# A change to a kernel

A Trainium2 kernel in raw Bass. Each change is traced through the code before it is run; then its result is given, and at the end why.

## The inputs

From the reference program:

~~~python
kernel_name = 'mk_dlrm_tower_d1_rec_r8_764e8f'
~~~

The reference program's inputs, by name, type and shape:

~~~text
r_dense_features: float32 [2048, 128]
ids: int32 [2048, 26]
tbl_0: float32 [12500, 128]
tbl_1: float32 [12500, 128]
tbl_2: float32 [1000, 128]
tbl_3: float32 [1000, 128]
tbl_4: float32 [12500, 128]
tbl_5: float32 [125000, 128]
tbl_6: float32 [1000, 128]
tbl_7: float32 [12500, 128]
tbl_8: float32 [1000, 128]
tbl_9: float32 [1000, 128]
tbl_10: float32 [12500, 128]
tbl_11: float32 [12500, 128]
tbl_12: float32 [1000, 128]
tbl_13: float32 [12500, 128]
tbl_14: float32 [1250, 128]
tbl_15: float32 [1000, 128]
tbl_16: float32 [12500, 128]
tbl_17: float32 [1250, 128]
tbl_18: float32 [12500, 128]
tbl_19: float32 [1000, 128]
tbl_20: float32 [1250, 128]
tbl_21: float32 [1250, 128]
tbl_22: float32 [1000, 128]
tbl_23: float32 [1000, 128]
tbl_24: float32 [1000, 128]
tbl_25: float32 [1000, 128]
W_top1: float32 [607, 512]
b_top1: float32 [512]
W_top2: float32 [512, 256]
b_top2: float32 [256]
W_top3: float32 [256, 1]
~~~

## The kernel

This version passes the check below.

~~~python
from contextlib import ExitStack
import concourse.bass as bass
from concourse import mybir
F32 = mybir.dt.float32
F32R = mybir.dt.float32r
F16 = mybir.dt.float16
I32 = mybir.dt.int32
ALU = mybir.AluOpType
ACT = mybir.ActivationFunctionType
P = 128
HOT = (2, 3, 8, 9, 22, 23, 24, 25)
HOT_TABLE = 1000
HOT_ROWS = 8
HOT_P = HOT_TABLE // HOT_ROWS
NF = 26
FEATS = NF + 1
COLD = tuple(f for f in range(NF) if f not in HOT)
ORDER = (0,) + tuple(f + 1 for f in COLD) + tuple(f + 1 for f in HOT)
STEP = FEATS + 1
PER_STEP = 14
PAIR_ROWS = (FEATS - 1) * PER_STEP
def pair_rows():
    number, n = {}, 0
    for a in range(FEATS):
        for b in range(a + 1, FEATS):
            number[a, b] = n
            n += 1
    out, seen = [], set()
    for g in range(FEATS - 1):
        for k in range(1, PER_STEP + 1):
            i, j = divmod(STEP * g + k, FEATS)
            a, b = sorted((ORDER[i], ORDER[j]))
            if a == b or (a, b) in seen:
                out.append(-1)
            else:
                seen.add((a, b))
                out.append(number[a, b])
    assert len(seen) == n
    return out
def dlrm_tower(nc, dense, ids, hot_ids, tables, w_pairs, w_dense, w_dense2, b1, w2, b2, w3, y):
    B, D = dense.shape
    H1, H2 = w2.shape
    TILES = B // P
    UNITS = TILES // 2
    UNIT = 2 * P
    NH, NC = len(HOT), len(COLD)
    M1, M2 = H1 // P, H2 // P
    LAYERS = M1 + M2 + 1
    HOT_PAIRS = NH // 2
    assert D == P
    COLD_RUNS = [list(range(r, min(r + 4, NC + 1))) for r in range(0, NC + 1, 4)]
    RUNS = len(COLD_RUNS)
    assert RUNS == 5
    ROWS = 32
    GROUP = 4
    CHUNKS = 4
    GROUPS = P // GROUP // CHUNKS
    PITCH = P
    WIDE = GROUP * FEATS
    TALL = ROWS * (GROUP - 1) + FEATS
    PQ = -(-PAIR_ROWS // P)
    K1 = PQ + 1
    LAST_ROWS = PAIR_ROWS - (PQ - 1) * P
    ONEHOTS = 3
    def fills(u):
        even, odd = 2 * u, 2 * u + 1
        out = [("cold", even, r) for r in range(3)]
        if u:
            out.append(("z", odd - 2, 0))
        out += [("cold", even, 3), ("cold", even, 4)]
        return out + [("cold", odd, r) for r in range(RUNS)] + [("z", even, 0)]
    FILLS = [fill for u in range(UNITS) for fill in fills(u)] + [("z", TILES - 1, 0)]
    NUMBER = {fill: n for n, fill in enumerate(FILLS)}
    with ExitStack() as ctx:
        def sb(name, shape, dt=F32):
            return ctx.enter_context(nc.sbuf_tensor(name, shape, dt))
        def ps(name, shape, dt=F32):
            return ctx.enter_context(nc.psum_tensor(name, shape, dt))
        def sem(name):
            return ctx.enter_context(nc.semaphore(name))
        idx = sb("idx", [P, TILES, NF], I32)
        hot_idx = sb("hot_idx", [P, B], F16)
        pick = sb("pick", [P, NH, P], F16)
        ident = sb("ident", [P, P])
        row_of = sb("row_of", [HOT_P, HOT_ROWS])
        emb = sb("emb", [P, 2, NC + 1, D])
        xT = sb("xT", [P, 2, P, ROWS])
        with nc.sbuf_tensor("stage", [HOT_P, NH, HOT_ROWS * D], F32) as stage:
            pass
        hot_low = sb("hot_low", [HOT_P, NH, HOT_ROWS * D], F32R)
        hot_high = sb("hot_high", [HOT_P, NH, HOT_ROWS * D], F32R)
        with nc.sbuf_tensor("ones", [P, P], F32) as ones:
            pass
        onehot = [sb(f"onehot{i}", [HOT_P, HOT_ROWS, UNIT], F32R) for i in range(ONEHOTS)]
        zg = [sb(f"zg{a}", [P, FEATS, ROWS]) for a in range(2)]
        zf = sb("zf", [P, ROWS * FEATS])
        zc = sb("zc", [P, PQ * P])
        z_high = sb("z_high", [P, K1, UNIT], F32R)
        z_low = sb("z_low", [P, K1, UNIT], F32R)
        with nc.sbuf_tensor("wz", [P, K1, H1], F32) as wz:
            pass
        wz_low = sb("wz_low", [P, K1, H1], F32R)
        wz_high = sb("wz_high", [P, K1, H1], F32R)
        with nc.sbuf_tensor("w2s", [P, M1, H2], F32) as w2s:
            pass
        w2_low = sb("w2_low", [P, M1, H2], F32R)
        w2_high = sb("w2_high", [P, M1, H2], F32R)
        w3s = sb("w3s", [P, M2])
        b1s = sb("b1s", [P, M1])
        b2s = sb("b2s", [P, M2])
        with nc.sbuf_tensor("wd2", [P, H1], F32) as wd2:
            pass
        h1_high = sb("h1_high", [P, M1, UNIT], F32R)
        with nc.sbuf_tensor("hot_raw", [NH, B], I32) as hot_raw:
            pass
        h1_low = sb("h1_low", [P, M1, UNIT], F32R)
        h1 = sb("h1", [P, 2, UNIT])
        h2 = sb("h2", [P, M2, UNIT])
        y_sb = sb("y_sb", [P, TILES])
        t_ps = ps("t_ps", [P, 4, P])
        l_ps = ps("l_ps", [P, 2, UNIT])
        s_ps = ps("s_ps", [P, 2, UNIT])
        g_ps = [ps(f"g_ps{i}", [P, GROUPS, PITCH]) for i in range(2)]
        h_ps = ps("h_ps", [P, 512])
        idx_landed = sem("idx_landed")
        hot_raw_landed = sem("hot_raw_landed")
        dense_landed = [sem(f"dense_landed{a}") for a in range(2)]
        gathered = [[sem(f"gathered{a}_{r}") for r in range(RUNS)] for a in range(2)]
        table_landed = [sem(f"table_landed{h}") for h in range(NH)]
        w1_landed = sem("w1_landed")
        small_landed = sem("small_landed")
        ones_set = sem("ones_set")
        ident_ready = sem("ident_ready")
        rows_numbered = sem("rows_numbered")
        hot_idx_zero = sem("hot_idx_zero")
        hot_idx_ready = sem("hot_idx_ready")
        pick_ready = sem("pick_ready")
        pads_zero = sem("pads_zero")
        zg_zero = sem("zg_zero")
        wd_summed = sem("wd_summed")
        weights_high = sem("weights_high")
        weights_cut = sem("weights_cut")
        table_high = sem("table_high")
        table_cut = sem("table_cut")
        onehot_ready = sem("onehot_ready")
        spread = sem("spread")
        looked_up = sem("looked_up")
        hot_out = sem("hot_out")
        turned = sem("turned")
        emptied = sem("emptied")
        gram_done = sem("gram_done")
        out_act = sem("out_act")
        out_dve = sem("out_dve")
        z_turned = sem("z_turned")
        z_packed = sem("z_packed")
        z_cut = sem("z_cut")
        dense_high = sem("dense_high")
        dense_cut = sem("dense_cut")
        h_done = sem("h_done")
        h_ready = sem("h_ready")
        h_cut = sem("h_cut")
        y_done = sem("y_done")
        y_copied = sem("y_copied")
        y_stored = sem("y_stored")
        block = ctx.enter_context(nc.Block())
        dense_tiles = dense.rearrange("(p t) d -> p t d", t=TILES)
        def weight_chunk(i):
            if i < K1:
                rows = LAST_ROWS if i == PQ - 1 else P
                return wz_high[0:rows, i, :], wz_low[0:rows, i, :], wz[0:rows, i, :]
            return w2_high[:, i - K1, :], w2_low[:, i - K1, :], w2s[:, i - K1, :]
        def gram_out(t, j, c):
            own = g_ps[c % 2][ROWS * j:ROWS * j + FEATS, :, FEATS * j:FEATS * (j + 1)]
            to = zg[t % 2][ROWS * j:ROWS * j + FEATS, :, GROUPS * c:GROUPS * (c + 1)]
            return to, own.rearrange("r n g -> r g n")
        def dve_parts(t, c):
            return () if t % 2 and c == 0 else (2, 3)
        def dve_chunks(t, c):
            return sum(bool(dve_parts(a, b)) for a in range(t + 1) for b in range(CHUNKS) if (a, b) <= (t, c))
        def hidden_place(u, i):
            if u == UNITS - 1 and i < M1:
                return g_ps[i // 2][:, 4 * (i % 2):4 * (i % 2) + 2, :].rearrange("m a s -> m (a s)")
            return h_ps[:, 0:UNIT]
        @block.sync
        def _(sp):
            sp.dma_start(idx[:], ids.rearrange("(p t) f -> p t f", t=TILES)).then_inc(idx_landed, 16)
            sp.dma_start(hot_raw[:], hot_ids).then_inc(hot_raw_landed, 16)
            def load_dense(t):
                sp.dma_start(emb[:, t % 2, 0, :], dense_tiles[:, t, :]).then_inc(dense_landed[t % 2], 16)
            for h, f in enumerate(HOT):
                sp.dma_start(stage[:, h, :], tables[f].rearrange("(p k) d -> p (k d)", k=HOT_ROWS)
                             ).then_inc(table_landed[h], 16)
                if h == 1:
                    load_dense(0)
                    load_dense(1)
            sp.dma_start(wz[:, 0:PQ - 1, :], w_pairs[0:(PQ - 1) * P, :].rearrange("(q p) n -> p q n", p=P)
                         ).then_inc(w1_landed, 16)
            sp.dma_start(wz[0:LAST_ROWS, PQ - 1, :], w_pairs[(PQ - 1) * P:PAIR_ROWS, :]).then_inc(w1_landed, 16)
            sp.dma_start(wz[:, PQ, :], w_dense).then_inc(w1_landed, 16)
            sp.dma_start(wd2[:], w_dense2).then_inc(w1_landed, 16)
            sp.dma_start(w2s[:], w2.rearrange("(m p) n -> p m n", p=P)).then_inc(small_landed, 16)
            with nc.allow_non_contiguous_dma(reason="a few hundred words, once"):
                sp.dma_start(b1s[:], b1.rearrange("(m p) -> p m", p=P)).then_inc(small_landed, 16)
                sp.dma_start(b2s[:], b2.rearrange("(m p) -> p m", p=P)).then_inc(small_landed, 16)
                sp.dma_start(w3s[:], w3.rearrange("(m p) o -> p (m o)", p=P)).then_inc(small_landed, 16)
            for t in range(2, TILES):
                sp.wait_ge(turned, NUMBER["cold", t - 2, 0] + 1)
                load_dense(t)
            sp.wait_ge(y_copied, UNITS)
            y_rows = y.rearrange("(n j t) o -> j n (t o)", j=GROUP, t=TILES)
            for j in range(GROUP):
                sp.dma_start(y_rows[j], y_sb[ROWS * j:ROWS * (j + 1), :]).then_inc(y_stored, 16)
            sp.wait_ge(y_stored, 16 * GROUP)
        @block.gpsimd
        def _(pool):
            pool.memset(ones[:], 1.0).then_inc(ones_set, 1)
            pool.wait_ge(ones_set, 1)
            pool.affine_select(out=ident[:], in_=ones[:], compare_op=ALU.is_equal, fill=0.0, base=0,
                               pattern=[[-1, P]], channel_multiplier=1).then_inc(ident_ready, 1)
            pool.iota(row_of[:], [[1, HOT_ROWS]], base=0, channel_multiplier=HOT_ROWS,
                      allow_small_or_imprecise_dtypes=True).then_inc(rows_numbered, 1)
            pool.wait_ge(idx_landed, 16)
            for t in range(TILES):
                for r in range(RUNS):
                    if t >= 2:
                        pool.wait_ge(turned, NUMBER["cold", t - 2, r] + 1)
                    for place in COLD_RUNS[r]:
                        if place:
                            f = COLD[place - 1]
                            pool.indirect_dma_start(
                                emb[:, t % 2, place, :], None, tables[f][:, :],
                                bass.IndirectOffsetOnAxis(ap=idx[:, t, f:f + 1], axis=0)
                            ).then_inc(gathered[t % 2][r], 16)
        @block.tensor
        def _(pe):
            def begin(fill):
                n = NUMBER[fill]
                if n:
                    pe.wait_ge(emptied, n)
                    if FILLS[n - 1][0] == "z":
                        pe.wait_ge(z_cut, FILLS[n - 1][1] + 1)
                return t_ps
            def spread_indices(u, c):
                n = HOT_PAIRS * u + c
                if n == 0:
                    pe.wait_ge(hot_idx_ready, 1)
                    pe.wait_ge(pick_ready, 1)
                else:
                    pe.wait_ge(onehot_ready, 2 * n)
                for a in range(2):
                    last = pe.matmul(s_ps[:, a, :], pick[:, 2 * c + a, :], hot_idx[:, UNIT * u:UNIT * (u + 1)],
                                     start=True, stop=True)
                last.then_inc(spread, 1)
            def look_up(u, h):
                if h % 2 == 0 and (u or h):
                    pe.wait_ge(hot_out, HOT_PAIRS * u + h // 2)
                if u == 0:
                    pe.wait_ge(table_cut, h + 1)
                pe.wait_ge(onehot_ready, NH * u + h + 1)
                for part in (hot_low, hot_high):
                    for k in range(HOT_ROWS):
                        last = pe.matmul(l_ps[:, h % 2, :], part[:, h, P * k:P * (k + 1)],
                                         onehot[(NH * u + h) % ONEHOTS][:, k, :],
                                         start=(part is hot_low and k == 0),
                                         stop=(part is hot_high and k == HOT_ROWS - 1))
                last.then_inc(looked_up, 1)
            def turn(t, r):
                bank = begin(("cold", t, r))
                if r == 0:
                    pe.wait_ge(dense_landed[t % 2], 16 * (t // 2 + 1))
                pe.wait_ge(gathered[t % 2][r], 16 * (len(COLD_RUNS[r]) - (r == 0)) * (t // 2 + 1))
                for n, place in enumerate(COLD_RUNS[r]):
                    last = pe.transpose(bank[:, n, :], emb[:, t % 2, place, :], ident[:])
                last.then_inc(turned, 1)
            def gram(t, c):
                n = CHUNKS * t + c
                if c == 0:
                    pe.wait_ge(hot_out, HOT_PAIRS * (t // 2 + 1))
                    pe.wait_ge(emptied, NUMBER["cold", t, RUNS - 1] + 1)
                    if t == 0:
                        pe.wait_ge(pads_zero, 1)
                if n >= 2:
                    pe.wait_ge(out_act, n - 1)
                    pe.wait_ge(out_dve, dve_chunks(*divmod(n - 2, CHUNKS)))
                for i in range(GROUPS):
                    s0 = GROUP * (GROUPS * c + i)
                    four = xT[:, t % 2, s0:s0 + GROUP, :]
                    last = pe.matmul(g_ps[c % 2][0:TALL, i, 0:WIDE], four.rearrange("d s f -> d (s f)")[:, 0:TALL],
                                     four[:, :, 0:FEATS], start=True, stop=True)
                last.then_inc(gram_done, 1)
            def turn_z(t):
                bank = begin(("z", t, 0))
                pe.wait_ge(z_packed, t + 1)
                for q in range(PQ):
                    last = pe.transpose(bank[:, q, :], zc[:, P * q:P * (q + 1)], ident[:])
                last.then_inc(turned, 1)
            def in_parts(out, w_high, w_low, x_high, x_low, start, stop):
                pe.matmul(out, w_low, x_high, start=start, stop=False)
                pe.matmul(out, w_high, x_low, start=False, stop=False)
                return pe.matmul(out, w_high, x_high, start=False, stop=stop)
            def layer(u, i):
                out = hidden_place(u, i)
                if i == 0:
                    pe.wait_ge(z_cut, 2 * u + 2)
                    pe.wait_ge(dense_cut, u + 1)
                    if u == 0:
                        pe.wait_ge(weights_cut, K1 + M1)
                        pe.wait_ge(small_landed, 64)
                    else:
                        pe.wait_ge(y_copied, u)
                elif u < UNITS - 1 or i > M1:
                    pe.wait_ge(h_ready, (LAYERS - 1) * u + i)
                if i < M1:
                    cols = slice(P * i, P * (i + 1))
                    for q in range(K1):
                        rows = LAST_ROWS if q == PQ - 1 else P
                        last = in_parts(out, wz_high[0:rows, q, cols], wz_low[0:rows, q, cols],
                                        z_high[0:rows, q, :], z_low[0:rows, q, :], q == 0, q == K1 - 1)
                    last.then_inc(h_done, 1)
                elif i < M1 + M2:
                    cols = slice(P * (i - M1), P * (i - M1 + 1))
                    pe.wait_ge(h_cut, M1 * (u + 1))
                    for k in range(M1):
                        last = in_parts(out, w2_high[:, k, cols], w2_low[:, k, cols], h1_high[:, k, :],
                                        h1_low[:, k, :], k == 0, k == M1 - 1)
                    last.then_inc(h_done, 1)
                else:
                    pe.wait_ge(h_ready, (LAYERS - 1) * (u + 1))
                    for tile in range(2):
                        for c in range(M2):
                            last = pe.matmul(h_ps[:, tile:tile + 1], h2[:, c, P * tile:P * (tile + 1)],
                                             w3s[:, c:c + 1], start=(c == 0), stop=(c == M2 - 1))
                    last.then_inc(y_done, 1)
            spread_indices(0, 0)
            spread_indices(0, 1)
            pe.wait_ge(ident_ready, 1)
            for u in range(UNITS):
                even, odd = 2 * u, 2 * u + 1
                look_up(u, 0)
                turn(even, 0)
                look_up(u, 1)
                turn(even, 1)
                look_up(u, 2)
                spread_indices(u, 2)
                turn(even, 2)
                if u:
                    turn_z(even - 1)
                look_up(u, 3)
                turn(even, 3)
                if u:
                    layer(u - 1, 0)
                look_up(u, 4)
                spread_indices(u, 3)
                turn(even, 4)
                if u:
                    layer(u - 1, 1)
                look_up(u, 5)
                if u:
                    layer(u - 1, 2)
                turn(odd, 0)
                look_up(u, 6)
                if u:
                    layer(u - 1, 3)
                if u + 1 < UNITS:
                    spread_indices(u + 1, 0)
                look_up(u, 7)
                turn(odd, 1)
                if u:
                    layer(u - 1, 4)
                if u + 1 < UNITS:
                    spread_indices(u + 1, 1)
                gram(even, 0)
                turn(odd, 2)
                if u:
                    layer(u - 1, 5)
                gram(even, 1)
                turn(odd, 3)
                if u:
                    layer(u - 1, 6)
                gram(even, 2)
                turn(odd, 4)
                gram(even, 3)
                gram(odd, 0)
                gram(odd, 1)
                gram(odd, 2)
                turn_z(even)
                gram(odd, 3)
            turn_z(TILES - 1)
            for i in range(LAYERS):
                layer(UNITS - 1, i)
        @block.vector
        def _(dve):
            def one_hot(u, h):
                n = NH * u + h
                if h % 2 == 0:
                    dve.wait_ge(spread, HOT_PAIRS * u + h // 2 + 1)
                if n >= ONEHOTS:
                    dve.wait_ge(looked_up, n - ONEHOTS + 1)
                here = s_ps[0:HOT_P, h % 2, :].unsqueeze(1).to_broadcast([HOT_P, HOT_ROWS, UNIT])
                rows = row_of[:].unsqueeze(2).to_broadcast([HOT_P, HOT_ROWS, UNIT])
                dve.tensor_tensor(onehot[n % ONEHOTS][:], here, rows, ALU.is_equal).then_inc(onehot_ready, 1)
            def cut_table(h):
                dve.wait_ge(table_high, h + 1)
                dve.tensor_tensor(hot_low[:, h, :], stage[:, h, :], hot_high[:, h, :].bitcast(F32),
                                  ALU.subtract).then_inc(table_cut, 1)
            def cut_weights(i):
                high, low, whole = weight_chunk(i)
                dve.wait_ge(weights_high, i + 1)
                dve.tensor_tensor(low, whole, high.bitcast(F32), ALU.subtract).then_inc(weights_cut, 1)
            def copy_gram(t, c):
                if t == 0 and c == 0:
                    dve.wait_ge(zg_zero, 1)
                dve.wait_ge(gram_done, CHUNKS * t + c + 1)
                for j in dve_parts(t, c):
                    last = dve.tensor_copy(*gram_out(t, j, c))
                last.then_inc(out_dve, 1)
            def pack(t):
                dve.wait_ge(out_act, CHUNKS * (t + 1))
                dve.wait_ge(out_dve, dve_chunks(t, CHUNKS - 1))
                dve.transpose(zf[:].rearrange("p (f g) -> p g f", g=FEATS), zg[t % 2][:]).then_inc(z_turned, 1)
                dve.wait_ge(z_turned, t + 1)
                if t:
                    dve.wait_ge(turned, NUMBER["z", t - 1, 0] + 1)
                dve.tensor_copy(zc[:, 0:PAIR_ROWS].rearrange("p (g k) -> p g k", k=PER_STEP),
                                zf[:, 0:STEP * (FEATS - 1)].rearrange("p (g c) -> p g c", c=STEP)[:, :, 1:PER_STEP + 1]
                                ).then_inc(z_packed, 1)
            def cut_z(t):
                half = slice(P * (t % 2), P * (t % 2 + 1))
                dve.wait_ge(emptied, NUMBER["z", t, 0] + 1)
                dve.tensor_tensor(z_low[:, 0:PQ, half], t_ps[:, 0:PQ, :], z_high[:, 0:PQ, half].bitcast(F32),
                                  ALU.subtract).then_inc(z_cut, 1)
            def cut_dense(u):
                dve.wait_ge(dense_high, u + 1)
                dve.tensor_tensor(z_low[:, PQ, :].rearrange("d (a j n) -> d a j n", a=2, j=GROUP),
                                  xT[:, :, :, 0].rearrange("d a (n j) -> d a j n", j=GROUP),
                                  z_high[:, PQ, :].bitcast(F32).rearrange("d (a j n) -> d a j n", a=2, j=GROUP),
                                  ALU.subtract).then_inc(dense_cut, 1)
            def cut_h(u, i):
                dve.wait_ge(h_ready, (LAYERS - 1) * u + i + 1)
                dve.tensor_tensor(h1_low[:, i, :], h1[:, i % 2, :], h1_high[:, i, :].bitcast(F32),
                                  ALU.subtract).then_inc(h_cut, 1)
            dve.memset(hot_idx[:], 0.0).then_inc(hot_idx_zero, 1)
            dve.wait_ge(ident_ready, 1)
            for h in range(NH):
                last = dve.tensor_copy(pick[:, h, :], ident[:, h:h + 1].to_broadcast([P, P]))
            last.then_inc(pick_ready, 1)
            dve.wait_ge(hot_raw_landed, 16)
            dve.wait_ge(hot_idx_zero, 1)
            dve.tensor_copy(hot_idx[0:NH, :], hot_raw[:]).then_inc(hot_idx_ready, 1)
            dve.wait_ge(rows_numbered, 1)
            one_hot(0, 0)
            cut_table(0)
            dve.memset(zc[:, PAIR_ROWS:], 0.0)
            for a in range(2):
                last = dve.memset(xT[:, a, :, FEATS:ROWS], 0.0)
            last.then_inc(pads_zero, 1)
            for a in range(2):
                last = dve.memset(zg[a][:], 0.0)
            last.then_inc(zg_zero, 1)
            for h in range(1, 3):
                one_hot(0, h)
                cut_table(h)
            for u in range(UNITS):
                even, odd = 2 * u, 2 * u + 1
                if u:
                    pack(even - 1)
                one_hot(u, 3)
                if u == 0:
                    cut_table(3)
                one_hot(u, 4)
                if u:
                    cut_z(even - 1)
                else:
                    cut_table(4)
                one_hot(u, 5)
                if u:
                    cut_h(u - 1, 0)
                else:
                    cut_table(5)
                one_hot(u, 6)
                if u:
                    cut_h(u - 1, 1)
                else:
                    cut_table(6)
                one_hot(u, 7)
                if u:
                    cut_h(u - 1, 2)
                else:
                    cut_table(7)
                if u + 1 < UNITS:
                    one_hot(u + 1, 0)
                if u:
                    cut_h(u - 1, 3)
                if u + 1 < UNITS:
                    one_hot(u + 1, 1)
                    one_hot(u + 1, 2)
                copy_gram(even, 0)
                copy_gram(even, 1)
                cut_dense(u)
                copy_gram(even, 2)
                copy_gram(even, 3)
                pack(even)
                copy_gram(odd, 1)
                copy_gram(odd, 2)
                cut_z(even)
                copy_gram(odd, 3)
                if u == 0:
                    dve.wait_ge(w1_landed, 64)
                    dve.tensor_tensor(wz[:, PQ, :], wz[:, PQ, :], wd2[:], ALU.add).then_inc(wd_summed, 1)
                    for i in range(K1 + M1):
                        cut_weights(i)
            pack(TILES - 1)
            cut_z(TILES - 1)
            for i in range(M1):
                cut_h(UNITS - 1, i)
        @block.scalar
        def _(act):
            def table_part(h):
                act.wait_ge(table_landed[h], 16)
                act.copy(hot_high[:, h, :], stage[:, h, :]).then_inc(table_high, 1)
            def weight_part(i):
                high, _, whole = weight_chunk(i)
                act.copy(high, whole).then_inc(weights_high, 1)
            def copy_hot(u, c):
                if c == 0 and u:
                    act.wait_ge(gram_done, CHUNKS * 2 * u)
                act.wait_ge(looked_up, NH * u + 2 * c + 2)
                place = NC + 1 + 2 * c
                act.copy(xT[:, :, :, place:place + 2],
                         l_ps[:].rearrange("d h (a s) -> d a s h", a=2)).then_inc(hot_out, 1)
            def copy_cold(t, r):
                places = COLD_RUNS[r]
                act.wait_ge(turned, NUMBER["cold", t, r] + 1)
                if r == 0 and t >= 2:
                    act.wait_ge(gram_done, CHUNKS * (t - 1))
                    act.wait_ge(dense_cut, t // 2)
                act.copy(xT[:, t % 2, :, places[0]:places[-1] + 1],
                         t_ps[:, 0:len(places), :].rearrange("d f s -> d s f")).then_inc(emptied, 1)
            def copy_gram(t, c):
                if c == 0 and t >= 2:
                    act.wait_ge(z_turned, t - 1)
                if c == 0 and t == 0:
                    act.wait_ge(zg_zero, 1)
                act.wait_ge(gram_done, CHUNKS * t + c + 1)
                for j in range(GROUP - len(dve_parts(t, c))):
                    last = act.copy(*gram_out(t, j, c))
                last.then_inc(out_act, 1)
            def copy_z(t):
                half = slice(P * (t % 2), P * (t % 2 + 1))
                act.wait_ge(turned, NUMBER["z", t, 0] + 1)
                if t >= 2 and t % 2 == 0:
                    act.wait_ge(h_done, (LAYERS - 1) * (t // 2 - 1) + M1)
                act.copy(z_high[:, 0:PQ, half], t_ps[:, 0:PQ, :]).then_inc(emptied, 1)
            def copy_dense(u):
                act.wait_ge(emptied, NUMBER["cold", 2 * u + 1, 0] + 1)
                if u:
                    act.wait_ge(h_done, (LAYERS - 1) * (u - 1) + M1)
                act.copy(z_high[:, PQ, :].rearrange("d (a j n) -> d a j n", a=2, j=GROUP),
                         xT[:, :, :, 0].rearrange("d a (n j) -> d a j n", j=GROUP)).then_inc(dense_high, 1)
            def layer(u, i):
                if i < M1:
                    act.wait_ge(h_done, (LAYERS - 1) * u + i + 1)
                    if i >= 2 or u:
                        act.wait_ge(h_cut, M1 * u + i - 1)
                    act.activation(h1_high[:, i, :], hidden_place(u, i), ACT.Relu, bias=b1s[:, i:i + 1])
                    act.activation(h1[:, i % 2, :], hidden_place(u, i), ACT.Relu,
                                   bias=b1s[:, i:i + 1]).then_inc(h_ready, 1)
                elif i < M1 + M2:
                    act.wait_ge(h_done, (LAYERS - 1) * u + i + 1)
                    act.activation(h2[:, i - M1, :], hidden_place(u, i), ACT.Relu,
                                   bias=b2s[:, i - M1:i - M1 + 1]).then_inc(h_ready, 1)
                else:
                    act.wait_ge(y_done, u + 1)
                    act.copy(y_sb[:, 2 * u:2 * u + 2], h_ps[:, 0:2]).then_inc(y_copied, 1)
            table_part(0)
            table_part(1)
            for u in range(UNITS):
                even, odd = 2 * u, 2 * u + 1
                copy_cold(even, 0)
                if u == 0:
                    table_part(2)
                copy_hot(u, 0)
                copy_cold(even, 1)
                if u == 0:
                    table_part(3)
                copy_cold(even, 2)
                if u:
                    copy_z(even - 1)
                else:
                    table_part(4)
                copy_hot(u, 1)
                copy_cold(even, 3)
                if u == 1:
                    act.wait_ge(small_landed, 64)
                if u:
                    layer(u - 1, 0)
                else:
                    table_part(5)
                copy_cold(even, 4)
                if u:
                    layer(u - 1, 1)
                else:
                    table_part(6)
                copy_hot(u, 2)
                if u:
                    layer(u - 1, 2)
                copy_cold(odd, 0)
                if u:
                    layer(u - 1, 3)
                else:
                    table_part(7)
                copy_hot(u, 3)
                copy_cold(odd, 1)
                if u:
                    layer(u - 1, 4)
                copy_dense(u)
                copy_gram(even, 0)
                copy_cold(odd, 2)
                if u:
                    layer(u - 1, 5)
                copy_gram(even, 1)
                copy_cold(odd, 3)
                if u:
                    layer(u - 1, 6)
                copy_gram(even, 2)
                copy_cold(odd, 4)
                copy_gram(even, 3)
                copy_gram(odd, 0)
                copy_gram(odd, 1)
                copy_gram(odd, 2)
                copy_z(even)
                copy_gram(odd, 3)
                if u == 0:
                    act.wait_ge(wd_summed, 1)
                    act.wait_ge(w1_landed, 64)
                    act.wait_ge(small_landed, 64)
                    for i in range(K1 + M1):
                        weight_part(i)
            copy_z(TILES - 1)
            for i in range(LAYERS):
                layer(UNITS - 1, i)
def kernel(**inputs):
    import numpy as _np
    import concourse.bacc as _bacc
    from concourse import mybir as _mybir
    from concourse.bass_utils import run_bass_kernel_spmd as _run
    nc = _bacc.Bacc("TRN2", target_bir_lowering=False, num_devices=1)
    laid = {name: _np.asarray(value) for name, value in inputs.items()}
    w1 = laid.pop("W_top1")
    ids = laid["ids"]
    B = ids.shape[0]
    D = laid["r_dense_features"].shape[1]
    laid["hot_ids"] = ids.reshape(P, B // P, -1)[:, :, list(HOT)].transpose(2, 1, 0).reshape(len(HOT), B)
    rows = pair_rows()
    pairs = _np.concatenate([w1[D:w1.shape[0] - D], _np.zeros_like(w1[0:1])])
    laid["W_pairs"] = pairs[_np.array(rows)]
    laid["W_dense"] = w1[0:D]
    laid["W_dense2"] = w1[w1.shape[0] - D:]
    arrays, aps = {}, {}
    for name, value in laid.items():
        a = _np.ascontiguousarray(value)
        arrays[f"in_{name}"] = a
        aps[name] = nc.dram_tensor(f"in_{name}", a.shape, _mybir.dt.from_np(a.dtype), kind="ExternalInput").ap()
    y = nc.dram_tensor("out_y", (B, 1), _mybir.dt.float32, kind="ExternalOutput").ap()
    dlrm_tower(nc, aps["r_dense_features"], aps["ids"], aps["hot_ids"], [aps[f"tbl_{f}"] for f in range(NF)],
               aps["W_pairs"], aps["W_dense"], aps["W_dense2"], aps["b_top1"], aps["W_top2"], aps["b_top2"],
               aps["W_top3"], y)
    r = _run(nc, [arrays], core_ids=[0])
    return r.results[0]["out_y"]
~~~

## The check

Each version is built for the chip and then run in the instruction-level simulator with its race detector on. The run must end, and the outputs must be finite and agree with the reference within bounds. A version can fail by a data race, a semaphore race, a deadlock, NaN or inf, wrong values, a read of memory that it has not written, or a refusal by the build. The simulator fills memory that was never written with NaN and refuses most reads of bytes that still belong to an earlier tile.

## Change 1, to the kernel above

~~~diff
--- before.py
+++ after.py
@@ -37,7 +37,7 @@
                 out.append(number[a, b])
     assert len(seen) == n
     return out
-def dlrm_tower(nc, dense, ids, hot_ids, tables, w_pairs, w_dense, w_dense2, b1, w2, b2, w3, y):
+def dlrm_tower(nc, dense, ids, hot_ids, tables, w_pairs, w_dense, w_dense2, w2, small, y):
     B, D = dense.shape
     H1, H2 = w2.shape
     TILES = B // P
@@ -64,10 +64,10 @@
     ONEHOTS = 3
     def fills(u):
         even, odd = 2 * u, 2 * u + 1
-        out = [("cold", even, r) for r in range(3)]
+        out = [("cold", even, 0), ("cold", even, 1)]
         if u:
             out.append(("z", odd - 2, 0))
-        out += [("cold", even, 3), ("cold", even, 4)]
+        out += [("cold", even, r) for r in range(2, RUNS)]
         return out + [("cold", odd, r) for r in range(RUNS)] + [("z", even, 0)]
     FILLS = [fill for u in range(UNITS) for fill in fills(u)] + [("z", TILES - 1, 0)]
     NUMBER = {fill: n for n, fill in enumerate(FILLS)}
@@ -105,9 +105,8 @@
             pass
         w2_low = sb("w2_low", [P, M1, H2], F32R)
         w2_high = sb("w2_high", [P, M1, H2], F32R)
-        w3s = sb("w3s", [P, M2])
-        b1s = sb("b1s", [P, M1])
-        b2s = sb("b2s", [P, M2])
+        small_s = sb("small_s", [P, M1 + 2 * M2])
+        b1s, b2s, w3s = small_s[:, 0:M1], small_s[:, M1:M1 + M2], small_s[:, M1 + M2:]
         with nc.sbuf_tensor("wd2", [P, H1], F32) as wd2:
             pass
         h1_high = sb("h1_high", [P, M1, UNIT], F32R)
@@ -128,6 +127,7 @@
         gathered = [[sem(f"gathered{a}_{r}") for r in range(RUNS)] for a in range(2)]
         table_landed = [sem(f"table_landed{h}") for h in range(NH)]
         w1_landed = sem("w1_landed")
+        w2_landed = sem("w2_landed")
         small_landed = sem("small_landed")
         ones_set = sem("ones_set")
         ident_ready = sem("ident_ready")
@@ -161,7 +161,7 @@
         h_cut = sem("h_cut")
         y_done = sem("y_done")
         y_copied = sem("y_copied")
-        y_stored = sem("y_stored")
+        y_stored = [sem(f"y_stored{a}") for a in range(2)]
         block = ctx.enter_context(nc.Block())
         dense_tiles = dense.rearrange("(p t) d -> p t d", t=TILES)
         def weight_chunk(i):
@@ -174,43 +174,46 @@
             to = zg[t % 2][ROWS * j:ROWS * j + FEATS, :, GROUPS * c:GROUPS * (c + 1)]
             return to, own.rearrange("r n g -> r g n")
         def dve_parts(t, c):
-            return () if t % 2 and c == 0 else (2, 3)
+            return (2, 3) if t % 2 == 0 or t == TILES - 1 else ()
         def dve_chunks(t, c):
             return sum(bool(dve_parts(a, b)) for a in range(t + 1) for b in range(CHUNKS) if (a, b) <= (t, c))
         def hidden_place(u, i):
             if u == UNITS - 1 and i < M1:
                 return g_ps[i // 2][:, 4 * (i % 2):4 * (i % 2) + 2, :].rearrange("m a s -> m (a s)")
             return h_ps[:, 0:UNIT]
+        y_rows = y.rearrange("(n j t) o -> j n (t o)", j=GROUP, t=TILES)
+        def store(queue, j):
+            for i in (j, j + 1):
+                queue.dma_start(y_rows[i], y_sb[ROWS * i:ROWS * (i + 1), :]).then_inc(y_stored[j // 2], 16)
+            queue.wait_ge(y_stored[j // 2], 32)
         @block.sync
         def _(sp):
             sp.dma_start(idx[:], ids.rearrange("(p t) f -> p t f", t=TILES)).then_inc(idx_landed, 16)
             sp.dma_start(hot_raw[:], hot_ids).then_inc(hot_raw_landed, 16)
             def load_dense(t):
                 sp.dma_start(emb[:, t % 2, 0, :], dense_tiles[:, t, :]).then_inc(dense_landed[t % 2], 16)
+            def load_weights():
+                sp.wait_ge(looked_up, NH - 2)
+                sp.dma_start(wz[:, 0:PQ - 1, :], w_pairs[0:(PQ - 1) * P, :].rearrange("(q p) n -> p q n", p=P)
+                             ).then_inc(w1_landed, 16)
+                sp.dma_start(wz[0:LAST_ROWS, PQ - 1, :], w_pairs[(PQ - 1) * P:PAIR_ROWS, :]).then_inc(w1_landed, 16)
+                sp.dma_start(wz[:, PQ, :], w_dense).then_inc(w1_landed, 16)
+                sp.dma_start(wd2[:], w_dense2).then_inc(w1_landed, 16)
+                sp.dma_start(w2s[:], w2.rearrange("(m p) n -> p m n", p=P)).then_inc(w2_landed, 16)
             for h, f in enumerate(HOT):
                 sp.dma_start(stage[:, h, :], tables[f].rearrange("(p k) d -> p (k d)", k=HOT_ROWS)
                              ).then_inc(table_landed[h], 16)
                 if h == 1:
                     load_dense(0)
                     load_dense(1)
-            sp.dma_start(wz[:, 0:PQ - 1, :], w_pairs[0:(PQ - 1) * P, :].rearrange("(q p) n -> p q n", p=P)
-                         ).then_inc(w1_landed, 16)
-            sp.dma_start(wz[0:LAST_ROWS, PQ - 1, :], w_pairs[(PQ - 1) * P:PAIR_ROWS, :]).then_inc(w1_landed, 16)
-            sp.dma_start(wz[:, PQ, :], w_dense).then_inc(w1_landed, 16)
-            sp.dma_start(wd2[:], w_dense2).then_inc(w1_landed, 16)
-            sp.dma_start(w2s[:], w2.rearrange("(m p) n -> p m n", p=P)).then_inc(small_landed, 16)
-            with nc.allow_non_contiguous_dma(reason="a few hundred words, once"):
-                sp.dma_start(b1s[:], b1.rearrange("(m p) -> p m", p=P)).then_inc(small_landed, 16)
-                sp.dma_start(b2s[:], b2.rearrange("(m p) -> p m", p=P)).then_inc(small_landed, 16)
-                sp.dma_start(w3s[:], w3.rearrange("(m p) o -> p (m o)", p=P)).then_inc(small_landed, 16)
+            sp.dma_start(small_s[:], small).then_inc(small_landed, 16)
             for t in range(2, TILES):
                 sp.wait_ge(turned, NUMBER["cold", t - 2, 0] + 1)
                 load_dense(t)
+                if t == 2:
+                    load_weights()
             sp.wait_ge(y_copied, UNITS)
-            y_rows = y.rearrange("(n j t) o -> j n (t o)", j=GROUP, t=TILES)
-            for j in range(GROUP):
-                sp.dma_start(y_rows[j], y_sb[ROWS * j:ROWS * (j + 1), :]).then_inc(y_stored, 16)
-            sp.wait_ge(y_stored, 16 * GROUP)
+            store(sp, 0)
         @block.gpsimd
         def _(pool):
             pool.memset(ones[:], 1.0).then_inc(ones_set, 1)
@@ -219,11 +222,24 @@
                                pattern=[[-1, P]], channel_multiplier=1).then_inc(ident_ready, 1)
             pool.iota(row_of[:], [[1, HOT_ROWS]], base=0, channel_multiplier=HOT_ROWS,
                       allow_small_or_imprecise_dtypes=True).then_inc(rows_numbered, 1)
+            def keep_pace(t, r):
+                u = t // 2
+                if u == 0:
+                    done = (0, 0, 1, 2, 3, 4, 5, 6, 7, 8)[RUNS * t + r]
+                    if done:
+                        pool.wait_ge(looked_up, done)
+                elif t % 2:
+                    pool.wait_ge(looked_up, NH * u + (2, 3, 5, 6, 7)[r])
+                elif r == 0:
+                    pool.wait_ge(looked_up, NH * u)
+                else:
+                    pool.wait_ge(gram_done, 2 * CHUNKS * (u - 1) + (1, 3, 5, 8)[r - 1])
             pool.wait_ge(idx_landed, 16)
             for t in range(TILES):
                 for r in range(RUNS):
                     if t >= 2:
                         pool.wait_ge(turned, NUMBER["cold", t - 2, r] + 1)
+                    keep_pace(t, r)
                     for place in COLD_RUNS[r]:
                         if place:
                             f = COLD[place - 1]
@@ -298,28 +314,33 @@
                 pe.matmul(out, w_low, x_high, start=start, stop=False)
                 pe.matmul(out, w_high, x_low, start=False, stop=False)
                 return pe.matmul(out, w_high, x_high, start=False, stop=stop)
+            def hidden_chunk(u, i, q, start, stop):
+                cols = slice(P * i, P * (i + 1))
+                rows = LAST_ROWS if q == PQ - 1 else P
+                return in_parts(hidden_place(u, i), wz_high[0:rows, q, cols], wz_low[0:rows, q, cols],
+                                z_high[0:rows, q, :], z_low[0:rows, q, :], start, stop)
             def layer(u, i):
                 out = hidden_place(u, i)
+                n = (LAYERS - 1) * u + i
                 if i == 0:
                     pe.wait_ge(z_cut, 2 * u + 2)
                     pe.wait_ge(dense_cut, u + 1)
                     if u == 0:
-                        pe.wait_ge(weights_cut, K1 + M1)
-                        pe.wait_ge(small_landed, 64)
+                        pe.wait_ge(weights_cut, K1)
+                        pe.wait_ge(small_landed, 16)
                     else:
                         pe.wait_ge(y_copied, u)
                 elif u < UNITS - 1 or i > M1:
-                    pe.wait_ge(h_ready, (LAYERS - 1) * u + i)
+                    pe.wait_ge(h_ready, n)
                 if i < M1:
-                    cols = slice(P * i, P * (i + 1))
                     for q in range(K1):
-                        rows = LAST_ROWS if q == PQ - 1 else P
-                        last = in_parts(out, wz_high[0:rows, q, cols], wz_low[0:rows, q, cols],
-                                        z_high[0:rows, q, :], z_low[0:rows, q, :], q == 0, q == K1 - 1)
+                        last = hidden_chunk(u, i, q, q == 0, q == K1 - 1)
                     last.then_inc(h_done, 1)
                 elif i < M1 + M2:
                     cols = slice(P * (i - M1), P * (i - M1 + 1))
                     pe.wait_ge(h_cut, M1 * (u + 1))
+                    if u == 0:
+                        pe.wait_ge(weights_cut, K1 + M1)
                     for k in range(M1):
                         last = in_parts(out, w2_high[:, k, cols], w2_low[:, k, cols], h1_high[:, k, :],
                                         h1_low[:, k, :], k == 0, k == M1 - 1)
@@ -331,6 +352,19 @@
                             last = pe.matmul(h_ps[:, tile:tile + 1], h2[:, c, P * tile:P * (tile + 1)],
                                              w3s[:, c:c + 1], start=(c == 0), stop=(c == M2 - 1))
                     last.then_inc(y_done, 1)
+            def last_first_layer():
+                u = UNITS - 1
+                pe.wait_ge(out_act, CHUNKS * TILES)
+                pe.wait_ge(out_dve, dve_chunks(TILES - 1, CHUNKS - 1))
+                pe.wait_ge(dense_cut, UNITS)
+                for i in range(M1):
+                    hidden_chunk(u, i, PQ, True, False)
+                turn_z(TILES - 1)
+                pe.wait_ge(z_cut, TILES)
+                for i in range(M1):
+                    for q in range(PQ):
+                        last = hidden_chunk(u, i, q, False, q == PQ - 1)
+                    last.then_inc(h_done, 1)
             spread_indices(0, 0)
             spread_indices(0, 1)
             pe.wait_ge(ident_ready, 1)
@@ -339,44 +373,44 @@
                 look_up(u, 0)
                 turn(even, 0)
                 look_up(u, 1)
+                if u >= 2:
+                    layer(u - 2, M1)
                 turn(even, 1)
                 look_up(u, 2)
                 spread_indices(u, 2)
-                turn(even, 2)
                 if u:
                     turn_z(even - 1)
                 look_up(u, 3)
-                turn(even, 3)
-                if u:
-                    layer(u - 1, 0)
+                if u >= 2:
+                    layer(u - 2, M1 + 1)
+                turn(even, 2)
                 look_up(u, 4)
                 spread_indices(u, 3)
+                if u >= 2:
+                    layer(u - 2, M1 + M2)
+                look_up(u, 5)
+                turn(even, 3)
+                if u:
+                    layer(u - 1, 0)
+                look_up(u, 6)
                 turn(even, 4)
-                if u:
-                    layer(u - 1, 1)
-                look_up(u, 5)
-                if u:
-                    layer(u - 1, 2)
-                turn(odd, 0)
-                look_up(u, 6)
-                if u:
-                    layer(u - 1, 3)
                 if u + 1 < UNITS:
                     spread_indices(u + 1, 0)
+                if u:
+                    layer(u - 1, 1)
                 look_up(u, 7)
+                turn(odd, 0)
+                if u:
+                    layer(u - 1, 2)
+                gram(even, 0)
                 turn(odd, 1)
-                if u:
-                    layer(u - 1, 4)
                 if u + 1 < UNITS:
                     spread_indices(u + 1, 1)
-                gram(even, 0)
+                gram(even, 1)
                 turn(odd, 2)
                 if u:
-                    layer(u - 1, 5)
-                gram(even, 1)
+                    layer(u - 1, 3)
                 turn(odd, 3)
-                if u:
-                    layer(u - 1, 6)
                 gram(even, 2)
                 turn(odd, 4)
                 gram(even, 3)
@@ -385,8 +419,10 @@
                 gram(odd, 2)
                 turn_z(even)
                 gram(odd, 3)
-            turn_z(TILES - 1)
-            for i in range(LAYERS):
+            for i in range(M1, LAYERS):
+                layer(UNITS - 2, i)
+            last_first_layer()
+            for i in range(M1, LAYERS):
                 layer(UNITS - 1, i)
         @block.vector
         def _(dve):
@@ -444,19 +480,19 @@
             for h in range(NH):
                 last = dve.tensor_copy(pick[:, h, :], ident[:, h:h + 1].to_broadcast([P, P]))
             last.then_inc(pick_ready, 1)
+            for a in range(2):
+                last = dve.memset(zg[a][:], 0.0)
+            last.then_inc(zg_zero, 1)
             dve.wait_ge(hot_raw_landed, 16)
             dve.wait_ge(hot_idx_zero, 1)
             dve.tensor_copy(hot_idx[0:NH, :], hot_raw[:]).then_inc(hot_idx_ready, 1)
             dve.wait_ge(rows_numbered, 1)
             one_hot(0, 0)
-            cut_table(0)
             dve.memset(zc[:, PAIR_ROWS:], 0.0)
             for a in range(2):
                 last = dve.memset(xT[:, a, :, FEATS:ROWS], 0.0)
             last.then_inc(pads_zero, 1)
-            for a in range(2):
-                last = dve.memset(zg[a][:], 0.0)
-            last.then_inc(zg_zero, 1)
+            cut_table(0)
             for h in range(1, 3):
                 one_hot(0, h)
                 cut_table(h)
@@ -467,48 +503,58 @@
                 one_hot(u, 3)
                 if u == 0:
                     cut_table(3)
+                if u == 1:
+                    cut_weights(0)
+                    cut_weights(1)
                 one_hot(u, 4)
                 if u:
                     cut_z(even - 1)
                 else:
                     cut_table(4)
                 one_hot(u, 5)
-                if u:
-                    cut_h(u - 1, 0)
-                else:
+                if u == 0:
                     cut_table(5)
+                if u == 1:
+                    cut_weights(2)
+                    cut_weights(3)
                 one_hot(u, 6)
-                if u:
-                    cut_h(u - 1, 1)
-                else:
+                if u == 0:
                     cut_table(6)
                 one_hot(u, 7)
                 if u:
-                    cut_h(u - 1, 2)
+                    cut_h(u - 1, 0)
                 else:
                     cut_table(7)
                 if u + 1 < UNITS:
                     one_hot(u + 1, 0)
                 if u:
-                    cut_h(u - 1, 3)
+                    cut_h(u - 1, 1)
                 if u + 1 < UNITS:
                     one_hot(u + 1, 1)
+                if u:
+                    cut_h(u - 1, 2)
+                copy_gram(even, 0)
+                if u + 1 < UNITS:
                     one_hot(u + 1, 2)
-                copy_gram(even, 0)
                 copy_gram(even, 1)
+                if u == 1:
+                    for i in range(K1, K1 + M1):
+                        cut_weights(i)
+                if u:
+                    cut_h(u - 1, 3)
                 cut_dense(u)
                 copy_gram(even, 2)
                 copy_gram(even, 3)
                 pack(even)
-                copy_gram(odd, 1)
-                copy_gram(odd, 2)
+                if odd == TILES - 1:
+                    for c in range(CHUNKS - 1):
+                        copy_gram(odd, c)
                 cut_z(even)
-                copy_gram(odd, 3)
+                if odd == TILES - 1:
+                    copy_gram(odd, CHUNKS - 1)
                 if u == 0:
                     dve.wait_ge(w1_landed, 64)
                     dve.tensor_tensor(wz[:, PQ, :], wz[:, PQ, :], wd2[:], ALU.add).then_inc(wd_summed, 1)
-                    for i in range(K1 + M1):
-                        cut_weights(i)
             pack(TILES - 1)
             cut_z(TILES - 1)
             for i in range(M1):
@@ -580,48 +626,62 @@
                 if u == 0:
                     table_part(2)
                 copy_hot(u, 0)
+                if u == 0:
+                    table_part(3)
+                if u == 1:
+                    act.wait_ge(small_landed, 16)
+                    act.wait_ge(w1_landed, 64)
+                    weight_part(0)
+                    weight_part(1)
+                if u >= 2:
+                    layer(u - 2, M1)
                 copy_cold(even, 1)
-                if u == 0:
-                    table_part(3)
-                copy_cold(even, 2)
                 if u:
                     copy_z(even - 1)
                 else:
                     table_part(4)
                 copy_hot(u, 1)
+                if u == 0:
+                    table_part(5)
+                if u == 1:
+                    act.wait_ge(wd_summed, 1)
+                    weight_part(2)
+                    weight_part(3)
+                if u >= 2:
+                    layer(u - 2, M1 + 1)
+                copy_cold(even, 2)
+                if u == 0:
+                    table_part(6)
+                if u == 1:
+                    act.wait_ge(w2_landed, 16)
+                    weight_part(4)
+                    weight_part(5)
+                if u >= 2:
+                    layer(u - 2, M1 + M2)
+                copy_hot(u, 2)
+                if u == 0:
+                    table_part(7)
                 copy_cold(even, 3)
+                if u:
+                    layer(u - 1, 0)
+                copy_cold(even, 4)
                 if u == 1:
-                    act.wait_ge(small_landed, 64)
-                if u:
-                    layer(u - 1, 0)
-                else:
-                    table_part(5)
-                copy_cold(even, 4)
+                    weight_part(6)
+                    weight_part(7)
                 if u:
                     layer(u - 1, 1)
-                else:
-                    table_part(6)
-                copy_hot(u, 2)
+                copy_hot(u, 3)
+                copy_cold(odd, 0)
                 if u:
                     layer(u - 1, 2)
-                copy_cold(odd, 0)
+                copy_gram(even, 0)
+                copy_cold(odd, 1)
+                copy_gram(even, 1)
+                copy_cold(odd, 2)
                 if u:
                     layer(u - 1, 3)
-                else:
-                    table_part(7)
-                copy_hot(u, 3)
-                copy_cold(odd, 1)
-                if u:
-                    layer(u - 1, 4)
+                copy_cold(odd, 3)
                 copy_dense(u)
-                copy_gram(even, 0)
-                copy_cold(odd, 2)
-                if u:
-                    layer(u - 1, 5)
-                copy_gram(even, 1)
-                copy_cold(odd, 3)
-                if u:
-                    layer(u - 1, 6)
                 copy_gram(even, 2)
                 copy_cold(odd, 4)
                 copy_gram(even, 3)
@@ -630,15 +690,13 @@
                 copy_gram(odd, 2)
                 copy_z(even)
                 copy_gram(odd, 3)
-                if u == 0:
-                    act.wait_ge(wd_summed, 1)
-                    act.wait_ge(w1_landed, 64)
-                    act.wait_ge(small_landed, 64)
-                    for i in range(K1 + M1):
-                        weight_part(i)
+            for i in range(M1, LAYERS):
+                layer(UNITS - 2, i)
             copy_z(TILES - 1)
             for i in range(LAYERS):
                 layer(UNITS - 1, i)
+            act.wait_ge(y_copied, UNITS)
+            store(act, 2)
 def kernel(**inputs):
     import numpy as _np
     import concourse.bacc as _bacc
@@ -656,6 +714,8 @@
     laid["W_pairs"] = pairs[_np.array(rows)]
     laid["W_dense"] = w1[0:D]
     laid["W_dense2"] = w1[w1.shape[0] - D:]
+    laid["small"] = _np.concatenate(
+        [laid.pop(name).reshape(-1, P).T for name in ("b_top1", "b_top2", "W_top3")], axis=1)
     arrays, aps = {}, {}
     for name, value in laid.items():
         a = _np.ascontiguousarray(value)
@@ -663,7 +723,6 @@
         aps[name] = nc.dram_tensor(f"in_{name}", a.shape, _mybir.dt.from_np(a.dtype), kind="ExternalInput").ap()
     y = nc.dram_tensor("out_y", (B, 1), _mybir.dt.float32, kind="ExternalOutput").ap()
     dlrm_tower(nc, aps["r_dense_features"], aps["ids"], aps["hot_ids"], [aps[f"tbl_{f}"] for f in range(NF)],
-               aps["W_pairs"], aps["W_dense"], aps["W_dense2"], aps["b_top1"], aps["W_top2"], aps["b_top2"],
-               aps["W_top3"], y)
+               aps["W_pairs"], aps["W_dense"], aps["W_dense2"], aps["W_top2"], aps["small"], y)
     r = _run(nc, [arrays], core_ids=[0])
     return r.results[0]["out_y"]
~~~

### Trace

1. Hunks in order.
- The signature takes `w2, small, y`.
- `fills` puts the z fill after cold 1.
- `small_s` replaces `w3s`, `b1s`, `b2s`.
- `w2_landed` is new, and `y_stored` becomes two semaphores.
- `dve_parts` gives DVE nothing for odd tiles, except the last.
- `store` is shared by two queues. `load_weights` is gated by `looked_up`.
- Pool gains `keep_pace`.
- PE gains `hidden_chunk` and `last_first_layer`, `layer` splits its weight waits, and the PE loop is reordered: second layers run a unit later.
- DVE moves its memsets and spreads `cut_weights`. ACT spreads `weight_part`, is reordered, and stores two row blocks.
- The host builds `small`.

2. Constants. PAIR_ROWS = 26*14 = 364, PQ = 3, K1 = 4, LAST_ROWS = 108. The old schedule calls layers 0 to 6, so LAYERS = 7, M1 = 4, M2 = 2. K1+M1 = 8, and ACT issues `weight_part` 0 to 7 in unit 1. DVE cuts 0,1, then 2,3, then 4..7. The counts agree.

3. `small`. Each vector becomes `reshape(-1, P).T`: widths 4, 2, 2, total 8 = M1+2*M2. Order b1, b2, w3 matches the slices. Column m holds elements 128m..128m+127, as the old rearranges did. ACT waits `small_landed, 16` in unit 1 before layer(0,0). PE waits 16 in layer(0,0), before any `w3s` read. One DMA, one wait of 16.

4. Does the fill order agree on all engines? `fills`: cold even 0, 1, z(even-1), even 2,3,4, odd 0..4, z(even). PE: turn(even,0), turn(even,1), turn_z(even-1), turn(even,2) and onward, turn_z(even). ACT copies in that same order. The final z(TILES-1) is turned in `last_first_layer` and emptied after the loop. After z(even-1), `begin` for cold(even,2) waits `z_cut` even. The t_ps bank is therefore never refilled while DVE reads it.

5. Aliases from the `pass` blocks. `wz` lies under `wz_low`, `w2s` under `w2_low`, `wd2` under `h1_high`, `hot_raw` under `h1_low` and onward. Could ACT write `h1_high` in layer(0,0) before DVE has read `wd2`? ACT waits `wd_summed, 1` before `weight_part(2)`, ahead of layer(0,0). `hot_raw` is read in the DVE preamble by the copy that signals `hot_idx_ready`; PE waits for that before any `h_done`, and every write over `hot_raw`, by ACT's layers or by cut_h, follows an `h_done`. Chunks 0 and 1 of wz need only `w1_landed, 64`; chunk 3 is read after `wd_summed`. DVE writes each low part after `weights_high`, which follows ACT's read. For w2, ACT waits `w2_landed, 16`, and DVE inherits that through `weights_high`.

6. Unit 0 for a cycle. Pool waits 0,0,1,2,3 then 4..8. The gather for turn(0,2) needs look_up(0,0); that for turn(0,3) needs two lookups, that for turn(0,4) three; all precede those turns on PE. Gather (1,0) wants 4, and look_up(0,3) stands before turn(0,2). Gather (1,4) wants 8, before turn(1,4). ACT: table 2 follows copy_cold(0,0), table 3 copy_hot(0,0), table 5 copy_hot(0,1), table 7 copy_hot(0,2). Each predecessor needs only lookups 0,1 / 2,3 / 4,5, whose table cuts need tables 0..5. Nothing closes a ring. SP waits `looked_up` 6 before load_dense(3), which is wanted only in unit 1.

7. Unit 1. ACT's copy_hot(1,0) wants `looked_up` 10; one_hot(1,0..2) ran in unit 0. Weights 0,1 need only DMAs. DVE: pack(1), one_hot(1,3) on `looked_up` 9, cut_weights 0,1, one_hot(1,4) with spread(1,2) already issued by PE, then cut_z(1). PE's turn(2,2) waits for that cut, and turn_z(1) precedes it. Layer(0,0) wants `weights_cut` 4; cut_weights(2), (3) follow one_hot(1,5), which needs `looked_up` 11. That closes. Pool t=2, r=4 waits `gram_done` 8, all of unit 0. Pool t=3 waits 10,11,13,14,15, all met before turn(3,0).

8. Later units. PE runs layer(u-2,4), (u-2,5), (u-2,6), then layer(u-1,0). ACT's order is the same, so `h_done` and `h_ready` stay monotone: n = 6u+i. Layer(u-2,4) waits `h_cut` 4(u-1), given by cut_h(u-2,3) in the preceding unit. Layer(u-2,6) sits before look_up(u,5), and ACT's copy of y precedes copy_hot(u,2), which needs look_up 5: no cycle. Layer(u-1,0) waits `y_copied` u-1, so h_ps is free.
Is `h1_high` overwritten while layer 4 or 5 reads it? ACT's writes for unit u-1 wait on an `h_done` issued after those matmuls; the Trainium skill's tensor page has MATMULs complete in program order. `h1_low` follows through `h_ready`. The `h1` slots are guarded by `h_cut` M1*u+i-1.

9. Rest of the unit. cut_h(u-1,2) precedes DVE copy_gram(even,0); ACT layer(u-1,2) needs PE layer(u-1,2), which comes before gram(even,0). one_hot(u+1,2) needs spread(u+1,1), issued before gram(even,1); that spread wants one_hot(u+1,1), earlier on DVE. ACT layer(u-1,3) wants `h_cut` 4(u-1)+2, from cut_h(u-1,1). All are met.

10. copy_dense moved past copy_cold(odd,3). It waits `h_done` 6(u-1)+4, so no layer still reads z_high chunk 3, and DVE's z_low follows on `dense_high`. xT column 0 is rewritten only after `dense_cut` t//2. For z_high half 1, copy_z(3) has no `h_done` wait of its own; copy_z(2), earlier on ACT, waited `h_done` 4, after layer(0,3).

11. Gram shares. For odd tiles ACT copies all four quadrants; for even and last tiles DVE takes j=2,3, disjoint quadrants, so a shared bank does not collide under the PSUM page's bank × quadrant rule. `dve_chunks` counts through the same function. On the last unit DVE does c=0..2 after pack(even); gram(odd,2) wants (odd,0) only, and gram(odd,3) wants (odd,1). cut_z(even) waits for copy_z, after gram(odd,2). No ring. ACT's zg[1] writes at t=1 follow its own `zg_zero` wait at t=0; later ones follow `z_turned` t-1.

12. `last_first_layer`. g_ps[i] spans two banks: 8*128*4 = 4096 bytes. Places 0:2 and 4:6 start at bytes 0 and 2048, so the four i own four banks. `start=True` with chunk 3 clears one bank only, and the later q run with start False, stop at q=2. Each group covers 4 chunks by 3 products. The PE waits cover all gram copies, `dense_cut` UNITS and `z_cut` TILES. It has no `y_copied` wait: does layer(U-1,4) overwrite h_ps while y of unit U-2 is being copied? It waits `h_cut` M1*U, which rests on `h_ready` from ACT instructions after that copy in a FIFO engine. Ordered. ACT reads one bank while PE fills another.

13. Stores. SP sends j=0,1 and ACT j=2,3, each on its own semaphore with a wait of 32. Both wait `y_copied, UNITS`. ACT may issue plain DMAs. All four row blocks are written.

14. Weighing. No fault was met. The riskiest new access is the early accumulation into g_ps in `last_first_layer`, closed by `pe.wait_ge(out_act, CHUNKS * TILES)` and its out_dve companion; next comes `h1_high` over `wd2`, closed by `act.wait_ge(wd_summed, 1)`. The forecast is a pass, with the remaining doubt on an ordering ring missed in the long schedule.

Verdict before the run: it passes the check (chance of passing: 88 in 100).

### Result

The version passed the check. It also gave the right result on a Trainium2 chip.

## Why change 1 passed

A near version failed with a data race:

~~~text
RaceCondition: Single-core race (core 0)
WRITE(out_y) without proper synchronization with prior op WRITE(out_y) that updates y_stored to 32, but this WRITE only waited on y_stored >= 0. Both are SDMA packets (numbered per (queue, engine) ring, over the whole run, in the order their producers registered them): prior is packets on HWDGE queue of Activation (qActDynamicHW) engines 0,1,2,3,4,5,6,7,8,9,10,11,12,13,14,15 (#0 on engine 0); current is packets on HWDGE queue of SP (qSPDynamicHW) engines 0,1,2,3,4,5,6,7,8,9,10,11,12,13,14,15 (#34 on engine 0): different DMA queues, and nothing but a waited semaphore orders packets across queue [cut]
[cut]
~~~

From that version to this one:

~~~diff
--- before.py
+++ after.py
@@ -162,5 +162,5 @@
         y_done = sem("y_done")
         y_copied = sem("y_copied")
-        y_stored = sem("y_stored")
+        y_stored = [sem(f"y_stored{a}") for a in range(2)]
         block = ctx.enter_context(nc.Block())
         dense_tiles = dense.rearrange("(p t) d -> p t d", t=TILES)
@@ -185,5 +185,6 @@
         def store(queue, j):
             for i in (j, j + 1):
-                queue.dma_start(y_rows[i], y_sb[ROWS * i:ROWS * (i + 1), :]).then_inc(y_stored, 16)
+                queue.dma_start(y_rows[i], y_sb[ROWS * i:ROWS * (i + 1), :]).then_inc(y_stored[j // 2], 16)
+            queue.wait_ge(y_stored[j // 2], 32)
         @block.sync
         def _(sp):
@@ -213,7 +214,5 @@
                     load_weights()
             sp.wait_ge(y_copied, UNITS)
-            for j in range(0, GROUP, 2):
-                store(sp, j)
-            sp.wait_ge(y_stored, 16 * GROUP)
+            store(sp, 0)
         @block.gpsimd
         def _(pool):
~~~

The easy place to break is the split of the output over two queues. `store(queue, j)` writes row blocks j and j+1. Here SP runs `store(sp, 0)` and ACT runs `store(act, 2)`, so blocks 0,1 and 2,3 of `out_y` are disjoint and no order between the queues is needed.

In the near version SP looped `for j in range(0, GROUP, 2): store(sp, j)`, which is j = 0 and 2. ACT's `store(act, 2)` does not differ between the two versions. Blocks 2 and 3 were therefore written twice, with nothing ordering the two writers. The message fits: an Activation-queue WRITE(out_y), then an SP one that "only waited on y_stored >= 0". The rule comes from the message: nothing but a waited semaphore orders packets across queues. The DMA skill page agrees that DMAs are not ordered even on one engine.

The near version had one `y_stored` for six increments of 16 (96), while SP waited for `16 * GROUP` = 64, which either queue's increments could help fill. Now `y_stored[j // 2]` receives 2 × 16 = 32 from one queue, and that queue waits for 32. Both queues first wait for `y_copied, UNITS`, so `y_sb` is complete. The message names the race only. What the shared semaphore alone would have caused is not run.

The trace in hindsight. The forecast was right. Step 13 decides the place where the near version failed: SP sends blocks 0,1 and ACT blocks 2,3, each with its own semaphore and a wait of 32. It states this briefly and does not mention that overlapping blocks would race. Step 14 ranked the `last_first_layer` accumulation and `h1_high` over `wd2` as riskier; both are closed by the lines it quotes. The pass settles its doubt about an ordering ring in the long schedule, for the simulated run and the chip run. No step rested on left-out lines.

To carry over. When output stores are split over two DMA queues, list which row blocks each queue writes and check that none is written twice. Then check that each store's completion semaphore is waited for at its full total, over all the queues that feed it.
